# A change to a kernel

A Trainium2 kernel in raw Bass. Each change is traced through the code before it is run; then its result is given, and at the end why.

## The inputs

From the reference program:

~~~python
kernel_name = 'mk_seq_postln_d1_jaxref_r8_88bb48'
~~~

The reference program's inputs, by name, type and shape:

~~~text
L0_attn_X: float32 [8, 256, 256]
L0_attn_ln_g: float32 [256]
L0_attn_ln_b: float32 [256]
L0_attn_Wq: float32 [256, 256]
L0_attn_bq: float32 [256]
L0_attn_Wk: float32 [256, 256]
L0_attn_bk: float32 [256]
L0_attn_Wv: float32 [256, 256]
L0_attn_bv: float32 [256]
L0_attn_Wo: float32 [256, 256]
L0_attn_bo: float32 [256]
L0_ffn_gate_w: float32 [64, 256]
L0_ffn_gate_up_proj: float32 [64, 256, 192]
L0_ffn_down_proj: float32 [64, 96, 256]
L0_ffn_shared_gate_w: float32 [192, 256]
L0_ffn_shared_up_w: float32 [192, 256]
L0_ffn_shared_down_w: float32 [256, 192]
~~~

## The kernel

This version passes the check below. Parts that the changes do not touch are left out, as marked.

~~~python
from contextlib import ExitStack
import numpy as np
import concourse.bass as bass
from concourse import mybir
ALU = mybir.AluOpType
ACT = mybir.ActivationFunctionType
AX = mybir.AxisListType.X
F32 = mybir.dt.float32
BF16 = mybir.dt.bfloat16
U32 = mybir.dt.uint32
P = 128
D = 256
KD = D // P
NB = 8
S = 256
TILES = S // P
NT = NB * TILES
T = NB * S
NH = 16
DH = D // NH
HH = P // DH
E = 64
TOPK = 6
CAP = 64
FI = 96
# ... lines 26 to 29 left out
EPS = 1e-5
Q_SCALE = DH ** -0.5
COPIES = ((0, 3), (3, 2), (5, 1))
STACK = 6 * DH
NEGMAX = 3
# ... lines 35 to 40 left out
ROW = C_DEST + 8
AWAY = 65536.0
CHOOSE_STEPS = 11
# ... lines 44 to 47 left out
def moe_block_kernel(nc, io):
    with ExitStack() as ctx:
        def sb(name, shape, dt=F32):
            return ctx.enter_context(nc.sbuf_tensor(name, shape, dt))
        def sem(name):
            return ctx.enter_context(nc.semaphore(name))
# ... lines 54 to 62 left out
        before = sb("before", [P, P], BF16)
# ... lines 64 to 67 left out
        neg_half = sb("neg_half", [P, TILES])
        own_slot = sb("own_slot", [P, 1])
        wq = sb("wq", [P, KD, D])
        wk = sb("wk", [P, KD, D])
# ... lines 72 to 75 left out
        cols = sb("cols", [P, 8])
# ... lines 77 to 80 left out
        x_all = sb("x_all", [P, NT, D])
        stats1 = sb("stats1", [P, TILES, 6])
        mv1 = sb("mv1", [P, TILES, 2])
        ve1 = sb("ve1", [P, TILES])
        rstd1 = sb("rstd1", [P, TILES])
        xn = sb("xn", [P, TILES, D])
        xnT = sb("xnT", [P, KD, S])
        parts = sb("parts", [P, 4, 3, S], BF16)
        rest = sb("rest", [P, 4, S])
        qs = sb("qs", [STACK + NEGMAX, 2, NH, S], BF16)
        ks = sb("ks", [STACK + NEGMAX, 2, NH, S], BF16)
        vs = sb("vs", [P, 2, TILES, NH, 2 * DH])
        negmax = sb("negmax", [P, TILES, NH])
        negmax_rest = sb("negmax_rest", [P, TILES, NH])
        negmax_part = sb("negmax_part", [P, TILES, 3, NH], BF16)
        negmaxT = sb("negmaxT", [3 * NH, S], BF16)
# ... lines 97 to 105 left out
        row = sb("row", [P, 2, TILES, ROW])
# ... lines 107 to 142 left out
        gxT = z[:].rearrange("p i (k q) -> p i k q", k=KD)
        half_sum = xn[:]
        result = rest[:]
        weights_flat = wgu[:].rearrange("p n e k i -> p (n e k i)")
        routed = weights_flat[:, 0:RRING * TOPK * D].rearrange("p (c j d) -> p c j d", c=RRING, j=TOPK)
        y = weights_flat[:, RRING * TOPK * D:(RRING * TOPK + 4) * D].rearrange("p (c d) -> p c d", c=4)
        psM = [ctx.enter_context(nc.psum_tensor(f"psM{i}", [P, 512], F32)) for i in range(2)]
# ... lines 150 to 155 stand in the diff
        small_in = sem("small_in")
        bias3_in = sem("bias3_in")
        filled = sem("filled")
        x_in = sems("x_in", 3)
        consts = sem("consts")
        pool_step = sem("pool_step")
        setup_v = sem("setup_v")
        route_init = sem("route_init")
        bias_split = sem("bias_split")
        stats1_done = sem("stats1_done")
        mv1_done = sem("mv1_done")
        ve1_done = sem("ve1_done")
        rstd1_done = sem("rstd1_done")
        xn_done = sem("xn_done")
        xT_ps = sem("xT_ps")
        xnT_done = sem("xnT_done")
        qk_ps = sem("qk_ps")
        part1_done = sem("part1_done")
        rest_done = sem("rest_done")
        part2_done = sem("part2_done")
        part3_done = sem("part3_done")
        v_ps = sem("v_ps")
        vs_done = sem("vs_done")
        parts_out = sems("parts_out", 2)
        stack_in = sems("stack_in", 2)
        peak_ps = sem("peak_ps")
        peak_read = sem("peak_read")
        negmax_step = sem("negmax_step")
        negmaxT_ps = sem("negmaxT_ps")
        negmaxT_done = sem("negmaxT_done")
# ... lines 186 to 203 left out
        hraw_done = sem("hraw_done")
# ... lines 205 to 207 left out
        rank_read = sem("rank_read")
# ... lines 209 to 244 left out
        def count(b, per, k):
            it, c = b
            v = per * c + k
            return v if it is None else it * (2 * per) + v
        def count_half(b, per, k):
            it, c = b
            v = per * (c // 2) + k
            return v if it is None else it * per + v
        def wait(eng, s, value):
            if isinstance(value, int) and value <= 0:
                return
            eng.wait_ge(s, value)
        def wait_alone(eng, s, value):
            if isinstance(value, int) and value <= 0:
                return
            eng.wait_ge(s, value)
            if not isinstance(value, int):
                eng.nop(nofuse=True)
        def later(b, n):
            return (b[0], b[1] + n)
        def par(b):
            return b[1] % 2
        def tile_of(b, t):
# ... lines 268 to 274 stand in the diff
                for i in range(2, 4):
                    at(it, i)
            for i in range(NB - 2, NB + 2):
# ... lines 278 to 304 left out
        def nth(p, per, k):
            it, c = p
            v = per * c + k
            return v if it is None else it * (WRING * per) + v
        def nth_slot(p, ring, per, k):
            it, c = p
# ... lines 311 to 314 left out
        def _(sp):
# ... lines 316 to 332 left out
            def stack(b):
                wait_alone(sp, stack_in[par(b)], count_half(b, 16 * 12, 0))
                wait_alone(sp, part3_done, count(b, 2, 2))
                sp.dma_start(parts_d[par(b)].rearrange("m c p t -> p (m c) t"),
                             parts[:].rearrange("p m c t -> p (m c) t")).then_inc(parts_out[par(b)], 16)
                wait_alone(sp, parts_out[par(b)], count_half(b, 16, 16))
                wait_alone(sp, score_ps, count(b, 12, -12))
                src = parts_d[par(b)].rearrange("m c (d h) t -> m (c d) (h t)", h=HH)
                for m in range(2):
                    heads = slice(HH * m, HH * m + HH)
                    for part, (c0, n) in enumerate(COPIES):
                        sp.dma_start(qs[DH * c0:DH * (c0 + n), par(b), heads, :],
                                     src[m, 0:DH * n]).then_inc(stack_in[par(b)], 16)
                        sp.dma_start(ks[DH * c0:DH * (c0 + n), par(b), heads, :],
                                     src[2 + m, DH * part:DH * (part + 1)].unsqueeze(0).broadcast_to(
                                         (n, DH, HH * S))).then_inc(stack_in[par(b)], 16)
            def negmax_rows(b):
                wait_alone(sp, negmaxT_done, count(b, 1, 1))
# ... lines 351 to 357 stand in the diff
                    negmax_rows(m)
            run(sp, step)
            for i in range(2):
                sp.wait_ge(sent[i], 16 * CLEARS + 16 * 6 * TILES * NB // 2)
# ... lines 362 to 398 left out
            for c in range(4):
                sp.wait_ge(out_out[c], 16 * NT // 4)
# ... lines 401 to 406 stand in the diff
            g.memset(upper[:], 0.0).then_inc(pool_step, 1)
            g.memset(neg_half[:], -0.5).then_inc(consts, 1)
# ... lines 409 to 422 left out
                   allow_small_or_imprecise_dtypes=True).then_inc(consts, 1)
            for i in range(2):
# ... lines 425 to 430 stand in the diff
            gu_rows = io["gate_up"].rearrange("(n e) (k p) i -> n p e k i", e=2, p=P)
            dn_rows = io["down"].rearrange("(n e) i d -> n i e d", e=2)
# ... lines 433 to 438 left out
            per_part = T * TOPK // P * D
            for lo in range(0, per_part, 12 * blank):
# ... lines 441 to 451 stand in the diff
                wait(pool, ve2_done, count(b, 1, 1))
                g.tensor_tensor(rstd2[:], ve2[:], neg_half[:], ALU.pow).then_inc(rstd2_done, 1)
            def dispatch(b, t):
                if t == 0:
                    wait_alone(pool, sent[par(b)], count_half(b, 16 * 6 * TILES, 16 * CLEARS))
                    dest = row[:, par(b), :, C_DEST:C_DEST + 8]
                    g.tensor_scalar(dest, dest, float(2 * TOPK * S), None, ALU.add).then_inc(dest_cols, 1)
                    wait_alone(pool, dest_cols, count(b, 1, 1))
                    wait_alone(pool, x1_done, count(b, TILES, TILES))
                    wait_alone(pool, route_step, count(b, ROUTE_STEPS, ROUTE_STEPS))
                for j in range(TOPK):
                    g.indirect_dma_start(
                        out=slots_d, out_offset=bass.IndirectOffsetOnAxis(
# ... lines 465 to 480 stand in the diff
            pool.wait_ge(filled, 16 * fills)
            def scatter(p):
# ... lines 483 to 490 left out
            for n in range(NT):
                i = n % 2
                pool.wait_ge(mv3_done, n + 1)
                g.tensor_scalar(ve3[:, i:i + 1], mv3[:, i, 1:2], EPS, None, ALU.add).then_inc(ve3_done, 1)
                pool.wait_ge(ve3_done, n + 1)
                g.tensor_tensor(rstd3[:, n % 4:n % 4 + 1], ve3[:, i:i + 1], neg_half[:, 0:1], ALU.pow).then_inc(
                    rstd3_done, 1)
        @block.scalar
        def _(act):
            s = nc.scalar
            act.wait_ge(small_in, 32)
            def transpose_out(b):
# ... lines 503 to 530 stand in the diff
                        wait(act, pv_ps, count(b, 4, max(grp - 1, 0)))
                    s.activation(probs[:, grp % 2, 512 * j:512 * (j + 1)], psE[u % 2][:],
                                 ACT.Exp).then_inc(exp_done, 1)
            def negmax_out(b):
                wait(act, negmaxT_ps, count(b, 1, 1))
# ... lines 536 to 542 stand in the diff
                s.copy(x1T[:].rearrange("p k t -> p (k t)"), psG[0][:]).then_inc(x1T_done, 1)
            def gate_out(b):
                for t in range(TILES):
                    wait(act, gate_ps, count(b, 2, t + 1))
                    wait(act, route_step, count(b, ROUTE_STEPS, 0))
                    s.copy(logits[:, t], psG[1 - t][:, 0:E]).then_inc(logits_done, 1)
                    s.copy(hraw[:, bass.ds(tile_of(b, t), 1)].rearrange("p o n -> p (o n)"),
                           psG[1 - t][:, E:E + 2 * SI]).then_inc(hraw_done, 1)
            def keep_x1(b):
                wait(act, x1_done, count(b, TILES, TILES))
                s.copy(x_all[:, bass.ds(tile_of(b, 0), TILES)], row[:, par(b), :, 0:D]).then_inc(x1_kept, 1)
# ... lines 554 to 577 stand in the diff
                wait(act, h_done, count(b, TILES, t - 1))
                s.activation(h_gate[:, t], hraw[:, bass.ds(tile_of(b, t), 1), 0:SI].rearrange("p o n -> p (o n)"),
                             ACT.Silu).then_inc(h_silu, 1)
            def shared_T(b, t):
                wait(act, hT_ps, count(b, TILES, t + 1))
                wait(act, sd_ps, count(b, TILES, t - 1))
                s.copy(hT[:, t].rearrange("p c q -> p (c q)"), psM[t][0:FI, 0:2 * P]).then_inc(hT_done, 1)
            tile_steps(act, shared, shared_T)
            def rows_T(p):
# ... lines 587 to 589 left out
                s.copy(gxT[:, i].rearrange("p k q -> p (k q)"), psG[i][:, 0:D]).then_inc(gT_done, 1)
            def gates(p):
# ... lines 592 to 594 left out
                s.activation(gate[:, i], psO[i][:, 0:FI], ACT.Silu).then_inc(silu_done, 1)
            def outputs_high(p):
# ... lines 597 to 599 left out
                s.activation(eo[CAP:2 * CAP, c], psE[i][CAP:2 * CAP, 0:D], ACT.Copy,
                             scale=gx[CAP:2 * CAP, c, bass.ds(nth(p, 2, C_PROB + 1), 1)]).then_inc(eo_high, 1)
# ... lines 602 to 612 left out
            for n in range(NT):
# ... lines 614 to 616 left out
                s.activation(result[:, n % 4], y[:, n % 4], ACT.Identity, bias=shift3[:, i:i + 1],
                             scale=rstd3[:, n % 4:n % 4 + 1]).then_inc(result_done, 1)
# ... lines 619 to 627 stand in the diff
            v.tensor_scalar(cols[:, 4:6], cols[:, 4:6], Q_SCALE, None, ALU.mult).then_inc(setup_v, 1)
            rest_row = bias_rest[:]
            v.tensor_copy(bias_part[:, 0], bias_row[:]).then_inc(bias_split, 1)
            dve.wait_ge(bias_split, 1)
            v.tensor_tensor(rest_row, bias_row[:], bias_part[:, 0], ALU.subtract).then_inc(bias_split, 1)
# ... lines 633 to 635 left out
            v.tensor_tensor(rest_row, rest_row, bias_part[:, 1], ALU.subtract).then_inc(bias_split, 1)
            dve.wait_ge(bias_split, 4)
            v.tensor_copy(bias_part[:, 2], rest_row).then_inc(bias_split, 1)
            dve.wait_ge(consts, 10)
# ... lines 640 to 682 stand in the diff
                wait(dve, negmaxT_ps, count(b, 1, 0))
                v.tensor_copy(negmax_part[:, :, 0], negmax[:]).then_inc(negmax_step, 1)
                wait(dve, negmax_step, count(b, 4, 1))
                v.tensor_tensor(negmax_rest[:], negmax[:], negmax_part[:, :, 0], ALU.subtract).then_inc(
# ... lines 687 to 690 left out
                v.tensor_tensor(negmax_part[:, :, 2], negmax_rest[:], negmax_part[:, :, 1],
                                ALU.subtract).then_inc(negmax_step, 1)
            SUM_ROWS = [DH + i % DH for i in range(2 * DH)]
            def normalise(b, grp):
                if grp == 0:
                    wait_alone(dve, wo_ps, count(b, 1, 0))
                wait_alone(dve, pv_ps, count(b, 4, grp + 1))
                v.stream_shuffle(rowsum[:], psO[grp % 2][:, 0:S], SUM_ROWS).then_inc(rowsum_done, 1)
                wait(dve, rowsum_done, count(b, 4, grp + 1))
                v.reciprocal(rinv[:], rowsum[:]).then_inc(rinv_done, 1)
                wait(dve, rinv_done, count(b, 4, grp + 1))
                v.tensor_tensor(oT[:, grp], psO[grp % 2][:, 0:S], rinv[:], ALU.mult).then_inc(oT_done, 1)
            def norm_mid(b):
                wait(dve, wo_ps, count(b, 1, 1))
                v.tensor_tensor(z[:], psG[0][:].rearrange("p (t d) -> p t d", t=TILES), x_tiles(b),
                                ALU.add).then_inc(z_done, 1)
                wait(dve, z_done, count(b, 1, 1))
                for t in range(TILES):
                    v.bn_stats(stats2[:, t], z[:, t]).then_inc(stats2_done, 1)
                wait_alone(dve, stats2_done, count(b, TILES, TILES))
                for t in range(TILES):
                    v.bn_aggr(mv2[:, t], stats2[:, t]).then_inc(mv2_done, 1)
            def norm_mid_end(b):
                wait(dve, rstd2_done, count(b, 1, 1))
                wait(dve, sent[par(b)], count_half(b, 16 * 6 * TILES, 16 * CLEARS))
                wait(dve, x1_kept, count(b, 1, -1))
                for t in range(TILES):
                    v.tensor_scalar(row[:, par(b), t, 0:D], z[:, t], mv2[:, t, 0:1], rstd2[:, t:t + 1],
                                    ALU.subtract, ALU.mult).then_inc(x1_done, 1)
            def route_signals(b, done):
                def chained(ins):
                    done[0] += 1
                    ins.then_inc(route_step, 1)
                    wait_alone(dve, route_step, count(b, ROUTE_STEPS, done[0]))
                def loose(ins):
                    done[0] += 1
                    ins.then_inc(route_step, 1)
                return chained, loose
            def choose(b):
                r = row[:, par(b)]
                chained, loose = route_signals(b, [0])
# ... lines 732 to 737 left out
                chained(v.reciprocal(linv[:], lsum[:]))
                chained(v.tensor_tensor(r[:, :, C_PROB:C_PROB + E], lexp[:],
                                        linv[:].unsqueeze(2).broadcast_to((P, TILES, E)), ALU.mult))
                loose(v.max(top8[:, 0], r[:, 0, C_PROB:C_SENT + SENT]))
                chained(v.max(top8[:, 1], r[:, 1, C_PROB:C_SENT + SENT]))
                loose(v.match_replace(left[:, 0], top8[:, 0], r[:, 0, C_PROB:C_SENT + SENT], -1.0))
                chained(v.match_replace(left[:, 1], top8[:, 1], r[:, 1, C_PROB:C_SENT + SENT], -1.0))
                chained(v.tensor_scalar(chosen[:], left[:, :, 0:E], 0.0, None, ALU.is_lt))
                loose(v.tensor_tensor(earlier[:, 1], earlier[:, 0], chosen[:, 0], ALU.add))
            def place(b):
                r = row[:, par(b)]
                chained, loose = route_signals(b, [CHOOSE_STEPS])
                wait(dve, rank_ps, count(b, 1, 1))
                rank = psG[1][:, 0:TILES * E].rearrange("p (t e) -> p t e", t=TILES)
                loose(v.scalar_tensor_tensor(kept[:], rank, float(CAP), chosen[:], ALU.is_lt, ALU.mult))
                v.tensor_tensor(slot[:], rank, slot_base[:], ALU.add).then_inc(rank_read, 1)
                wait_alone(dve, rank_read, count(b, 1, 2))
                loose(v.tensor_tensor(earlier[:, 0], earlier[:, 1], chosen[:, 1], ALU.add))
                chained(v.tensor_tensor(slot[:], slot[:], kept[:], ALU.mult))
                loose(v.max(r[:, 0, C_SLOT:C_SLOT + 8], slot[:, 0]))
                chained(v.max(r[:, 1, C_SLOT:C_SLOT + 8], slot[:, 1]))
# ... lines 759 to 790 stand in the diff
            dve.wait_ge(x1_kept, NB)
            def shared(b, t):
                wait(dve, h_silu, count(b, TILES, t + 1))
                wait(dve, hT_ps, count(b, TILES, t - 1))
                v.tensor_tensor(h[:, t], h_gate[:, t],
                                hraw[:, bass.ds(tile_of(b, t), 1), SI:2 * SI].rearrange("p o n -> p (o n)"),
                                ALU.mult).then_inc(h_done, 1)
            def shared_out(b, t):
                wait(dve, sd_ps, count(b, TILES, t + 1))
                v.tensor_tensor(x_tiles(b, t), psE[t][:, 0:D], x_tiles(b, t), ALU.add).then_inc(sh_done, 1)
            tile_steps(dve, shared, shared_out)
            def destinations(p):
                c = p[1] % GRING
                wait_alone(dve, slots_in[c], nth_slot(p, GRING, 16, 16))
                v.tensor_scalar(own_slot[:], own_slot[:], float(P), None, ALU.add).then_inc(dest_step, 1)
# ... lines 806 to 847 left out
            for n in range(NT):
# ... lines 849 to 854 left out
                v.tensor_tensor(y[:, n % 4], psE[i][:, 0:D], half_sum[:, i], ALU.add).then_inc(y_done, 1)
                dve.wait_ge(y_done, n + 1)
                v.bn_stats(stats3[:, i], y[:, n % 4]).then_inc(stats3_done, 1)
                dve.wait_ge(stats3_done, n + 1)
                v.bn_aggr(mv3[:, i], stats3[:, i]).then_inc(mv3_done, 1)
# ... lines 860 to 863 left out
        def _(pe):
            mm = nc.tensor.matmul
# ... lines 866 to 911 stand in the diff
                               ks[0:STACK, i, 4 * u + j, 0:P], start=j == 0, stop=False, skip_group_check=True)
                        out, mask = bank[:].rearrange("p (h k) -> p h k", h=4), (P, 4, P)
                    else:
                        for j in range(2):
                            mm(bank[:, j * S:(j + 1) * S], qs[0:STACK, i, 2 * (u - 4) + j, P:S],
                               ks[0:STACK, i, 2 * (u - 4) + j, :], start=j == 0, stop=False,
                               skip_group_check=True)
# ... lines 919 to 932 stand in the diff
                i = par(b)
                grp, j = divmod(u, 3)
                if u == 0:
                    wait(pe, negmax_in[i], count_half(b, 48, 48))
                wait(pe, exp_done, count(b, 12, max(u - 1, 0)))
                for n in range(2 if j < 2 else 4):
                    h_, width, q0 = (4 * grp + 2 * j + n, S, 0) if j < 2 else (4 * grp + n, P, P)
                    keys = slice(0, P) if j < 2 else slice(P, S)
                    mm(psE[u % 2][:, n * width:(n + 1) * width], ks[:, i, h_, keys], qs[:, i, h_, q0:S],
                       start=n == 0, stop=False, skip_group_check=True)
                out = psE[u % 2][:].rearrange("p (h q) -> p h q", h=2 if j < 2 else 4)[:, :, 0:P]
                mm(out, ident_bf[:], lower[:].unsqueeze(1).broadcast_to((P, 2 if j < 2 else 4, P)), start=False,
                   stop=True, skip_group_check=True).then_inc(score_ps, 1)
            def weighted(b, grp):
# ... lines 947 to 952 stand in the diff
                    mm(bank[32 * j:32 * j + 32, 0:S], vs[:, i, 0, 4 * grp + j], probs[:, grp % 2, j * S:(j + 1) * S],
                       start=True, stop=False, skip_group_check=True)
                for j in range(4):
                    ins = mm(bank[32 * j:32 * j + 32, P:S], vs[:, i, 1, 4 * grp + j],
# ... lines 957 to 971 stand in the diff
                ins = mm(out, ones_bf[0:3, :], bias3[:, 1], start=False, stop=True)
                if t == TILES - 1:
                    ins.then_inc(wo_ps, 1)
            def x1_T(b):
                wait(pe, x1_done, count(b, TILES, TILES))
                for k in range(KD):
                    for t in range(TILES):
                        ins = nc.tensor.transpose(psG[0][:, k * S + t * P:k * S + (t + 1) * P],
                                                  row[:, par(b), t, k * P:(k + 1) * P], ident[:])
                ins.then_inc(x1T_ps, 1)
            def gate_project(b, f, r):
                wait(pe, x1T_done, count(b, 1, 1))
                if f:
                    wait(pe, vs_done, count(f, 1, 1))
                elif r:
                    wait(pe, rank_read, count(r, 1, 2))
                for t in range(TILES):
                    for k in range(KD):
# ... lines 990 to 1041 stand in the diff
            def shared_T(b, t):
                wait(pe, h_done, count(b, TILES, t + 1))
                wait(pe, hT_done, count(b, TILES, t - 1))
                for c in range(2):
                    ins = nc.tensor.transpose(psM[t][0:FI, c * P:(c + 1) * P], h[:, t, c * FI:(c + 1) * FI],
                                              ident[:])
                ins.then_inc(hT_ps, 1)
            def shared_down(b, t):
                wait(pe, hT_done, count(b, TILES, t + 1))
                wait(pe, sh_done, count(b, TILES, t - 1))
                for c in range(2):
                    ins = mm(psE[t][:, 0:D], hT[:, t, c], wsd[:, c], start=c == 0, stop=c == 1)
                ins.then_inc(sd_ps, 1)
# ... lines 1055 to 1061 left out
            def rows_T(p):
# ... lines 1063 to 1065 left out
                for k in range(KD):
                    ins = nc.tensor.transpose(psG[i][:, k * P:(k + 1) * P], gx[:, c, k * P:(k + 1) * P], ident[:])
                ins.then_inc(gT_ps, 1)
            def gate_up(p):
# ... lines 1070 to 1073 left out
                for k in range(KD):
                    for e in range(2):
                        ins = mm(psO[i][CAP * e:CAP * (e + 1), 0:2 * FI], gxT[:, i, k, CAP * e:CAP * (e + 1)],
# ... lines 1077 to 1083 left out
            def down(p):
# ... lines 1085 to 1088 left out
                for e in range(2):
                    ins = mm(psE[i][CAP * e:CAP * (e + 1), 0:D], hidT[:, i, CAP * e:CAP * (e + 1)], wdn[:, c, e],
# ... lines 1091 to 1104 left out
            for n in range(NT):
# ... lines 1106 to 1112 left out
                for j in range(3):
                    ins = mm(psE[i][:, 0:D], ident[:], routed[:, c, j], start=False, stop=j == 2)
# ... lines 1115 to 1145 left out
~~~

## The check

Each version is built for the chip and then run in the instruction-level simulator with its race detector on. The run must end, and the outputs must be finite and agree with the reference within bounds. A version can fail by a data race, a semaphore race, a deadlock, NaN or inf, wrong values, a read of memory that it has not written, or a refusal by the build. The simulator fills memory that was never written with NaN and refuses most reads of bytes that still belong to an earlier tile. The race detector takes semaphore waits and drains, with what follows from them, as order. Queue order serves between TensorE's matmuls and transposes, except in the row-tile case below; on another engine it does not order a compute instruction's write after an earlier compute instruction's read, whatever the distance. It also counts as data races, when nothing orders them, two engines on one PSUM bank and 32-partition quadrant, reads included; two matmuls from different row tiles of one tiling mode into one bank and quadrant; and two Pool instructions in which different Q7 cores both read or both write the same 16 partitions, the cores being counted from each operand's start partition. A wait on an engine's compute instruction covers its earlier compute instructions. Most reads of SBUF or PSUM bytes last written under another tensor's name are refused, padding included.

## Change 1, to the kernel above

~~~diff
--- before.py
+++ after.py
@@ -150,6 +150,8 @@
         psE = [ctx.enter_context(nc.psum_tensor(f"psE{i}", [P, 512], F32)) for i in range(2)]
         psO = [ctx.enter_context(nc.psum_tensor(f"psO{i}", [P, 512], F32)) for i in range(2)]
         psG = [ctx.enter_context(nc.psum_tensor(f"psG{i}", [P, 512], F32)) for i in range(2)]
+        qk_bank = [psG[1], psO[0]]
+        peak_bank = [psM[0], psM[1], psE[0], psE[1]]
         wq_in = sem("wq_in")
         wkv_in = sem("wkv_in")
         weights_in = sem("weights_in")
@@ -268,7 +270,7 @@
             return count(b, TILES, t)
         def run(eng, step):
             def at(it, i):
-                step(*[(it, b) if 0 <= b < NB else None for b in (i + 1, i, i - 1, i - 2, i + 2)])
+                step(*[(it, b) if 0 <= b < NB else None for b in (i + 1, i, i - 1, i - 2)])
             for i in range(-1, 2):
                 at(None, i)
             with eng.Fori(0, 2) as it:
@@ -351,7 +353,7 @@
                 for c in range(3):
                     sp.dma_start(qs[STACK + c:STACK + c + 1, par(b)],
                                  negmaxT[NH * c:NH * (c + 1), :]).then_inc(negmax_in[par(b)], 16)
-            def step(f, m, a, r, n):
+            def step(f, m, a, r):
                 if f:
                     stack(f)
                 if m:
@@ -401,6 +403,11 @@
         @block.gpsimd
         def _(pool):
             g = nc.gpsimd
+            def power_in(b):
+                wait_alone(pool, mv1_done, count(b, TILES, TILES))
+                g.tensor_scalar(ve1[:], mv1[:, :, 1], EPS, None, ALU.add).then_inc(ve1_done, 1)
+                wait(pool, ve1_done, count(b, 1, 1))
+                g.tensor_tensor(rstd1[:], ve1[:], neg_half[:], ALU.pow).then_inc(rstd1_done, 1)
             g.memset(zeros[:], 0.0).then_inc(pool_step, 1)
             g.memset(ident[:], 0.0).then_inc(pool_step, 1)
             g.memset(before[:], 1.0).then_inc(pool_step, 1)
@@ -425,6 +432,7 @@
                 g.iota(row[:, i, :, C_DEST:C_DEST + 8], [[TOPK * P, TILES], [1, 8]],
                        base=1 + (i - 2) * TOPK * S, channel_multiplier=TOPK,
                        allow_small_or_imprecise_dtypes=True).then_inc(consts, 1)
+            power_in((None, 0))
             flat = slots_d.rearrange("(p n) r -> p (n r)", p=P)
             for i in range(NSLOT // P // 4):
                 pool.dma_start(flat[:, i * 4 * ROW:(i + 1) * 4 * ROW], zeros[:]).then_inc(sent[i % 2], 16)
@@ -441,11 +449,6 @@
                 pool.dma_start(flat[:, lo:lo + 12 * blank].rearrange("p (n w) -> p n w", w=blank),
                                zeros[:, 0:blank].unsqueeze(1).broadcast_to((P, 12, blank))).then_inc(filled, 16)
             fills = per_part // (12 * blank)
-            def power_in(b):
-                wait_alone(pool, mv1_done, count(b, TILES, TILES))
-                g.tensor_scalar(ve1[:], mv1[:, :, 1], EPS, None, ALU.add).then_inc(ve1_done, 1)
-                wait(pool, ve1_done, count(b, 1, 1))
-                g.tensor_tensor(rstd1[:], ve1[:], neg_half[:], ALU.pow).then_inc(rstd1_done, 1)
             def power_mid(b):
                 wait_alone(pool, mv2_done, count(b, TILES, TILES))
                 g.tensor_scalar(ve2[:], mv2[:, :, 1], EPS, None, ALU.add).then_inc(ve2_done, 1)
@@ -465,16 +468,14 @@
                             ap=slot_idx[:, par(b), t, j:j + 1], axis=0),
                         in_=row[:, par(b), t, :], in_offset=None, bounds_check=NSLOT - 1,
                         oob_is_err=False).then_inc(sent[par(b)], 16)
-            def step(f, m, a, r, n):
-                if r:
-                    dispatch(r, 0)
+            def step(f, m, a, r):
+                if f and (f[0] is not None or f[1] > 0):
+                    power_in(f)
                 if a:
                     power_mid(a)
                 if r:
+                    dispatch(r, 0)
                     dispatch(r, 1)
-                if n:
-                    power_in(n)
-            power_in((None, 0))
             for i in range(2):
                 pool.wait_ge(sent[i], 16 * CLEARS)
             run(pool, step)
@@ -503,28 +504,29 @@
                 wait(act, xT_ps, count(b, 1, 1))
                 wait(act, v_ps, count(b, 1, 0))
                 for k in range(KD):
-                    s.activation(xnT[:, k], psG[0][:, k * S:(k + 1) * S], ACT.Identity,
+                    s.activation(xnT[:, k], psM[0][:, k * S:(k + 1) * S], ACT.Identity,
                                  bias=cols[:, 2 + k:3 + k], scale=cols[:, k:k + 1]).then_inc(xnT_done, 1)
-            def split_qk(b):
-                if b[0] is None and b[1] == 0:
-                    act.wait_ge(setup_v, 4)
-                before_b = later(b, -1)
-                if before_b[0] is not None or before_b[1] >= 0:
-                    wait(act, parts_out[par(before_b)], count_half(before_b, 16, 16))
-                for i in range(2):
-                    wait(act, qk_ps, count(b, 2, i + 1))
-                    for m in range(2):
-                        s.activation(parts[:, 2 * i + m, 0], psG[1 - i][:, m * S:(m + 1) * S], ACT.Identity,
-                                     bias=cols[:, 4 + 2 * i + m:5 + 2 * i + m]).then_inc(part1_done, 1)
-                    wait(act, rest_done, count(b, 4, 2 * i + 2))
-                    s.copy(parts[:, 2 * i:2 * i + 2, 1], rest[:, 2 * i:2 * i + 2]).then_inc(part2_done, 1)
+            def part1(b, i):
+                if i == 0:
+                    if b[0] is None and b[1] == 0:
+                        act.wait_ge(setup_v, 3)
+                    before_b = later(b, -1)
+                    if before_b[0] is not None or before_b[1] >= 0:
+                        wait(act, parts_out[par(before_b)], count_half(before_b, 16, 16))
+                wait(act, qk_ps, count(b, 2, i + 1))
+                for m in range(2):
+                    s.activation(parts[:, 2 * i + m, 0], qk_bank[i][:, m * S:(m + 1) * S], ACT.Identity,
+                                 bias=cols[:, 4 + 2 * i + m:5 + 2 * i + m]).then_inc(part1_done, 1)
+            def part2(b, i):
+                wait(act, rest_done, count(b, 4, 2 * i + 2))
+                s.copy(parts[:, 2 * i:2 * i + 2, 1], rest[:, 2 * i:2 * i + 2]).then_inc(part2_done, 1)
             def values(b):
                 wait(act, v_ps, count(b, 1, 1))
                 wait(act, pv_ps, count(b, 4, -4))
                 s.copy(vs[:, par(b), :, :, 0:DH],
                        psG[1][:].rearrange("p (t h d) -> p t h d", t=TILES, h=NH)).then_inc(vs_done, 1)
-            def exponents(b):
-                for u in range(12):
+            def exponents(b, lo, hi):
+                for u in range(lo, hi):
                     grp, j = divmod(u, 3)
                     wait(act, score_ps, count(b, 12, u + 1))
                     if j == 0:
@@ -536,7 +538,7 @@
                 prev = later(b, -1)
                 if prev[0] is not None or prev[1] >= 0:
                     wait(act, negmax_in[par(prev)], count_half(prev, 48, 48))
-                s.copy(negmaxT[:], psG[1][0:3 * NH, 0:S // 2].bitcast(BF16)).then_inc(negmaxT_done, 1)
+                s.copy(negmaxT[:], psO[1][0:3 * NH, 0:S // 2].bitcast(BF16)).then_inc(negmaxT_done, 1)
             def x1T_out(b):
                 wait(act, x1T_ps, count(b, 1, 1))
                 wait(act, gate_ps, count(b, 2, 0))
@@ -554,24 +556,30 @@
             def router_exp(b):
                 wait(act, route_step, count(b, ROUTE_STEPS, 2))
                 s.activation(lexp[:], lexp[:], ACT.Exp).then_inc(lexp_done, 1)
-            def step(f, m, a, r, n):
+            def step(f, m, a, r):
+                if r:
+                    router_exp(r)
+                if a:
+                    exponents(a, 0, 8)
                 if f:
                     transpose_out(f)
                 if r:
-                    router_exp(r)
+                    keep_x1(r)
+                if a:
+                    exponents(a, 8, 12)
                 if f:
-                    split_qk(f)
-                if a:
-                    exponents(a)
-                if f:
-                    values(f)
+                    part1(f, 0)
+                    part1(f, 1)
+                    part2(f, 0)
                 if a:
                     x1T_out(a)
-                    gate_out(a)
+                if f:
+                    part2(f, 1)
+                    values(f)
                 if m:
                     negmax_out(m)
                 if a:
-                    keep_x1(a)
+                    gate_out(a)
             run(act, step)
             act.wait_ge(hraw_done, NT)
             def shared(b, t):
@@ -619,9 +627,20 @@
         @block.vector
         def _(dve):
             v = nc.vector
+            def x_tiles(b, t=None):
+                if t is None:
+                    return x_all[:, bass.ds(tile_of(b, 0), TILES)]
+                return x_all[:, bass.ds(tile_of(b, t), 1)].rearrange("p o d -> p (o d)")
+            def stats_in(b):
+                wait(dve, x_in[min(b[1], 2)], 16)
+                for t in range(TILES):
+                    v.bn_stats(stats1[:, t], x_tiles(b, t)).then_inc(stats1_done, 1)
+                wait_alone(dve, stats1_done, count(b, TILES, TILES))
+                for t in range(TILES):
+                    v.bn_aggr(mv1[:, t], stats1[:, t]).then_inc(mv1_done, 1)
+            stats_in((None, 0))
             v.memset(wo[:], 0.0).then_inc(setup_v, 1)
             v.memset(vs[:], 1.0).then_inc(setup_v, 1)
-            v.memset(ks[STACK:STACK + NEGMAX], 1.0).then_inc(setup_v, 1)
             v.memset(earlier[:], 0.0).then_inc(route_init, 1)
             v.memset(row[:, :, :, C_SENT:C_SENT + SENT], 2.0).then_inc(rank_read, 1)
             dve.wait_ge(small_in, 32)
@@ -640,43 +659,31 @@
             v.tensor_copy(ident_bf[:], ident[:]).then_inc(setup_v, 1)
             dve.wait_ge(wq_in, 16)
             v.tensor_scalar(wq[:], wq[:], Q_SCALE, None, ALU.mult).then_inc(setup_v, 1)
-            def x_tiles(b, t=None):
-                if t is None:
-                    return x_all[:, bass.ds(tile_of(b, 0), TILES)]
-                return x_all[:, bass.ds(tile_of(b, t), 1)].rearrange("p o d -> p (o d)")
-            def stats_in(b):
-                wait(dve, x_in[min(b[1], 2)], 16)
-                for t in range(TILES):
-                    v.bn_stats(stats1[:, t], x_tiles(b, t)).then_inc(stats1_done, 1)
-                wait_alone(dve, stats1_done, count(b, TILES, TILES))
-                for t in range(TILES):
-                    v.bn_aggr(mv1[:, t], stats1[:, t]).then_inc(mv1_done, 1)
             def norm_in(b):
                 wait(dve, rstd1_done, count(b, 1, 1))
                 wait(dve, xT_ps, count(b, 1, 0))
                 for t in range(TILES):
                     v.tensor_scalar(xn[:, t], x_tiles(b, t), mv1[:, t, 0:1], rstd1[:, t:t + 1],
                                     ALU.subtract, ALU.mult).then_inc(xn_done, 1)
-            def split_qk(b):
-                for i in range(2):
-                    for m in range(2):
-                        mm = 2 * i + m
-                        wait(dve, part1_done, count(b, 4, 2 * i + 2))
-                        v.scalar_tensor_tensor(rest[:, mm], psG[1 - i][:, m * S:(m + 1) * S],
-                                               cols[:, 4 + mm:5 + mm], parts[:, mm, 0], ALU.add,
-                                               ALU.subtract).then_inc(rest_done, 1)
-                    wait(dve, part2_done, count(b, 2, i + 1))
-                    two = slice(2 * i, 2 * i + 2)
-                    v.tensor_tensor(parts[:, two, 2], rest[:, two], parts[:, two, 1],
-                                    ALU.subtract).then_inc(part3_done, 1)
+            def rest_of(b, i):
+                for m in range(2):
+                    mm = 2 * i + m
+                    wait(dve, part1_done, count(b, 4, 2 * i + 2))
+                    v.scalar_tensor_tensor(rest[:, mm], qk_bank[i][:, m * S:(m + 1) * S],
+                                           cols[:, 4 + mm:5 + mm], parts[:, mm, 0], ALU.add,
+                                           ALU.subtract).then_inc(rest_done, 1)
+            def part3(b, i):
+                wait(dve, part2_done, count(b, 2, i + 1))
+                two = slice(2 * i, 2 * i + 2)
+                v.tensor_tensor(parts[:, two, 2], rest[:, two], parts[:, two, 1], ALU.subtract).then_inc(part3_done, 1)
             def maxima(b, lo, hi):
                 for u in range(lo, hi):
                     wait(dve, peak_ps, count(b, 12, u + 1))
                     if u < 4:
-                        out, src = negmax[:, 0, 4 * u:4 * u + 4], psM[u % 2][:].rearrange("p (h k) -> p h k", h=4)
+                        out, src = negmax[:, 0, 4 * u:4 * u + 4], peak_bank[u % 4][:].rearrange("p (h k) -> p h k", h=4)
                     else:
                         w = u - 4
-                        out, src = negmax[:, 1, 2 * w:2 * w + 2], psM[u % 2][:].rearrange("p (h k) -> p h k", h=2)
+                        out, src = negmax[:, 1, 2 * w:2 * w + 2], peak_bank[u % 4][:].rearrange("p (h k) -> p h k", h=2)
                     v.tensor_reduce(out, src, AX, ALU.max, negate=True).then_inc(peak_read, 1)
             def negmax_split(b):
                 wait(dve, peak_read, count(b, 12, 12))
@@ -759,32 +766,40 @@
                 chained(v.tensor_scalar(away[:], r[:, :, C_SLOT:C_SLOT + 8], 0.0, AWAY, ALU.is_equal, ALU.mult))
                 loose(v.scalar_tensor_tensor(slot_idx[:, par(b)], r[:, :, C_SLOT:C_SLOT + 8], -1.0, away[:],
                                              ALU.add, ALU.add))
-            def step(f, m, a, r, n):
+            def step(f, m, a, r):
                 if f:
+                    if f[0] is not None or f[1] > 0:
+                        stats_in(f)
                     norm_in(f)
+                if f and f[0] is None and f[1] == 0:
+                    v.memset(ks[STACK:STACK + NEGMAX], 1.0).then_inc(setup_v, 1)
                 if r:
                     choose(r)
-                if f:
-                    split_qk(f)
-                if r:
-                    place(r)
                 if a:
                     for grp in range(4):
                         normalise(a, grp)
                 if m:
-                    maxima(m, 0, 6)
+                    maxima(m, 0, 4)
                 if a:
                     norm_mid(a)
                 if m:
-                    maxima(m, 6, 9)
+                    maxima(m, 4, 6)
+                if f:
+                    rest_of(f, 0)
+                if r:
+                    place(r)
                 if a:
                     norm_mid_end(a)
                 if m:
+                    maxima(m, 6, 9)
+                if f:
+                    part3(f, 0)
+                    rest_of(f, 1)
+                if m:
                     maxima(m, 9, 12)
                     negmax_split(m)
-                if n:
-                    stats_in(n)
-            stats_in((None, 0))
+                if f:
+                    part3(f, 1)
             dve.wait_ge(route_init, 1)
             dve.wait_ge(rank_read, 1)
             run(dve, step)
@@ -866,46 +881,50 @@
             pe.wait_ge(consts, 10)
             def transpose_in(b):
                 wait(pe, xn_done, count(b, TILES, TILES))
-                wait(pe, rest_done, count(b, 4, 0))
-                wait(pe, hraw_done, count(b, TILES, -2 * TILES))
+                wait(pe, peak_read, count(b, 12, -12))
                 for k in range(KD):
                     for t in range(TILES):
-                        ins = nc.tensor.transpose(psG[0][:, k * S + t * P:k * S + (t + 1) * P],
+                        ins = nc.tensor.transpose(psM[0][:, k * S + t * P:k * S + (t + 1) * P],
                                                   xn[:, t, k * P:(k + 1) * P], ident[:])
                 ins.then_inc(xT_ps, 1)
-            def project(b):
-                if b[0] is None and b[1] == 0:
-                    pe.wait_ge(setup_v, 6)
-                    pe.wait_ge(wkv_in, 32)
-                    pe.wait_ge(bias3_in, 48)
-                wait(pe, xnT_done, count(b, KD, KD))
-                for i, (w, bank) in enumerate(((wq, psG[1]), (wk, psG[0]))):
-                    if i == 0:
-                        wait(pe, negmaxT_done, count(b, 1, -1))
-                        if b[0] is None and b[1] == 1:
-                            pe.wait_ge(vs_done, 1)
-                    for m in range(2):
-                        for k in range(KD):
-                            ins = mm(bank[:, m * S:(m + 1) * S], w[:, k, m * P:(m + 1) * P], xnT[:, k],
-                                     start=k == 0, stop=k == KD - 1)
-                    ins.then_inc(qk_ps, 1)
-            def values(b, r):
+            def project(b, i, a, r):
+                if i == 0:
+                    if b[0] is None and b[1] == 0:
+                        pe.wait_ge(setup_v, 5)
+                        pe.wait_ge(wkv_in, 32)
+                        pe.wait_ge(bias3_in, 48)
+                    wait(pe, xnT_done, count(b, KD, KD))
+                    if r:
+                        wait(pe, rank_read, count(r, 1, 2))
+                    else:
+                        wait(pe, vs_done, count(b, 1, 0))
+                elif not a:
+                    wait(pe, rest_done, count(b, 4, 0))
+                w, bank = (wq, wk)[i], qk_bank[i]
+                for m in range(2):
+                    for k in range(KD):
+                        ins = mm(bank[:, m * S:(m + 1) * S], w[:, k, m * P:(m + 1) * P], xnT[:, k],
+                                 start=k == 0, stop=k == KD - 1)
+                ins.then_inc(qk_ps, 1)
+            def values(b):
                 wait(pe, rest_done, count(b, 4, 2))
-                if r:
-                    wait(pe, rank_read, count(r, 1, 2))
                 for t in range(TILES):
                     for k in range(KD):
                         mm(psG[1][:, t * D:(t + 1) * D], xnT[:, k, t * P:(t + 1) * P], wv[:, k],
                            start=k == 0, stop=False)
                     ins = mm(psG[1][:, t * D:(t + 1) * D], ones_bf[0:3, :], bias3[:, 0], start=False, stop=True)
                 ins.then_inc(v_ps, 1)
-            def peak(b, lo, hi):
+            def peak(b, lo, hi, f=None):
                 i = par(b)
                 if lo == 0:
                     wait(pe, stack_in[i], count_half(b, 16 * 12, 16 * 12))
+                    if b[0] is None and b[1] == 0:
+                        pe.wait_ge(setup_v, 6)
+                    if f:
+                        wait(pe, xnT_done, count(f, KD, KD))
                 for u in range(lo, hi):
-                    wait(pe, peak_read, count(b, 12, u - 1))
-                    bank = psM[u % 2]
+                    wait(pe, peak_read, count(b, 12, max(u - 3, 0)))
+                    bank = peak_bank[u % 4]
                     if u < 4:
                         for j in range(4):
                             mm(bank[:, j * P:(j + 1) * P], qs[0:STACK, i, 4 * u + j, 0:P],
@@ -919,14 +938,12 @@
                         out, mask = bank[:].rearrange("p (h k) -> p h k", h=2)[:, :, P:S], (P, 2, P)
                     mm(out, ident_bf[:], upper[:].unsqueeze(1).broadcast_to(mask), start=False, stop=True,
                        skip_group_check=True).then_inc(peak_ps, 1)
-            def negmax_T(b, a, f):
+            def negmax_T(b, a):
                 wait_alone(pe, negmax_step, count(b, 4, 4))
-                if a:
-                    wait_alone(pe, hraw_done, count(a, TILES, 1))
-                elif f:
-                    wait_alone(pe, vs_done, count(f, 1, 1))
+                if not a:
+                    wait(pe, negmaxT_done, count(b, 1, 0))
                 for t in range(TILES):
-                    ins = nc.tensor.transpose(psG[1][0:3 * NH, t * P // 2:(t + 1) * P // 2].bitcast(BF16),
+                    ins = nc.tensor.transpose(psO[1][0:3 * NH, t * P // 2:(t + 1) * P // 2].bitcast(BF16),
                                               negmax_part[:, t].rearrange("p c h -> p (c h)"), ident_bf[:])
                 ins.then_inc(negmaxT_ps, 1)
             def scores(b, u):
@@ -947,6 +964,8 @@
                 i, bank = par(b), psO[grp % 2]
                 if grp == 0:
                     wait(pe, vs_done, count(b, 1, 1))
+                    if b[0] is not None or b[1] + 2 <= NB:
+                        wait(pe, rest_done, count(b, 4, 8))
                 wait(pe, exp_done, count(b, 12, 3 * grp + 3))
                 wait(pe, oT_done, count(b, 4, max(grp - 1, 0)))
                 for j in range(4):
@@ -957,15 +976,12 @@
                              probs[:, grp % 2, 1024 + j * P:1024 + (j + 1) * P], start=False, stop=True,
                              skip_group_check=True)
                 ins.then_inc(pv_ps, 1)
-            def out_project(b, f, t):
+            def out_project(b, t):
                 if t == 0:
                     if b[0] is None and b[1] == 0:
                         pe.wait_ge(weights_in, 16 * 6)
                     wait(pe, oT_done, count(b, 4, 4))
-                    if f:
-                        wait(pe, rest_done, count(f, 4, 4))
-                    else:
-                        wait(pe, hraw_done, count(b, TILES, 0))
+                    wait(pe, hraw_done, count(b, TILES, 0))
                 out = psG[0][:, t * D:(t + 1) * D]
                 for grp in range(4):
                     mm(out, oT[:, grp, t * P:(t + 1) * P], wo[:, grp], start=grp == 0, stop=False)
@@ -990,52 +1006,52 @@
                         ins = mm(psG[1 - t][:, 0:E + 2 * SI], x1T[:, k, t * P:(t + 1) * P], wgate[:, k],
                                  start=k == 0, stop=k == KD - 1)
                     ins.then_inc(gate_ps, 1)
-            def rank(b, f):
+            def rank(b):
                 wait(pe, route_step, count(b, ROUTE_STEPS, CHOOSE_STEPS))
-                if f:
-                    wait(pe, rest_done, count(f, 4, 2))
-                else:
-                    wait(pe, negmaxT_done, min(b[1] + 2, NB))
-                    wait(pe, hraw_done, count(b, TILES, 1))
+                wait(pe, hraw_done, count(b, TILES, 1))
                 out = psG[1][:, 0:TILES * E]
                 mm(out, before[:], chosen[:].rearrange("p t e -> p (t e)"), start=True, stop=False)
                 mm(out, ones_bf[:], earlier[:].rearrange("p t e -> p (t e)"), start=False,
                    stop=True).then_inc(rank_ps, 1)
-            def step(f, m, a, r, n):
-                if f:
-                    transpose_in(f)
-                    project(f)
+            def step(f, m, a, r):
                 if a:
-                    scores(a, 0)
-                    scores(a, 1)
-                if r:
-                    rank(r, f)
-                if a:
-                    for u in range(2, 12):
+                    for u in range(12):
                         scores(a, u)
                         if u in (4, 7, 10):
                             weighted(a, (u - 4) // 3)
+                        if u == 4 and f:
+                            transpose_in(f)
+                        if u == 7 and r:
+                            rank(r)
                     weighted(a, 3)
+                else:
+                    if f:
+                        transpose_in(f)
+                    if r:
+                        rank(r)
+                if m:
+                    peak(m, 0, 4, f)
+                if a:
+                    out_project(a, 0)
+                    out_project(a, 1)
                 if f:
-                    values(f, r)
-                if m:
-                    peak(m, 0, 4)
-                if a:
-                    out_project(a, f, 0)
+                    project(f, 0, a, r)
                 if m:
                     peak(m, 4, 6)
-                if a:
-                    out_project(a, f, 1)
+                if f:
+                    project(f, 1, a, r)
                 if m:
                     peak(m, 6, 9)
                 if a:
                     x1_T(a)
                 if m:
                     peak(m, 9, 12)
+                if f:
+                    values(f)
+                if m:
+                    negmax_T(m, a)
                 if a:
                     gate_project(a, f, r)
-                if m:
-                    negmax_T(m, a, f)
             run(pe, step)
             pe.wait_ge(peak_read, 12 * NB)
             pe.wait_ge(exp_done, 12 * NB)
~~~

### Trace

1. Hunks in order.
 - Bank lists: `qk_bank = [psG[1], psO[0]]`, `peak_bank = [psM[0], psM[1], psE[0], psE[1]]`.
 - `run`: the step loses its fifth argument `n`; SP's signature follows.
 - Pool: `power_in` moves up and its first call precedes the clears; the step becomes power_in(f), power_mid(a), dispatch(r, 0), dispatch(r, 1).
 - ACT: xT is read from psM[0]; `split_qk` becomes `part1`/`part2`; negmaxT is read from psO[1]; exponents are cut at 8; the step is reordered.
 - DVE: `stats_in` moves to the front; the ks memset moves after `norm_in` of block 0; `split_qk` becomes `rest_of`/`part3`; maxima use four banks; the step is reordered.
 - PE: `transpose_in` goes to psM[0], `project` is split per matrix, `values` loses its rank wait, `peak` uses four banks, `negmax_T` goes to psO[1], `weighted` gains a rest_done wait, `rank` loses two waits, and the step is reordered.

2. Schedule. `at(it, i)` gives f=i+1, m=i, a=i-1, r=i-2. Trip i=-1 has f=0. Trip i=0 has f=1, m=0. Trip i=1 has f=2, m=1, a=0. Trip i=2, the first in the loop, has f=3, m=2, a=1, r=0. Trips 2 to 5 come from the loop, 6 to 9 after it.

3. Setup counts. Does `act.wait_ge(setup_v, 3)` cover cols? The order of increments is wo, vs, cols, so cols is the third; ident_bf is 4, wq is 5, and the ks memset is 6. PE waits 5 in `project` of block 0 and 6 in `peak` of block 0. Rows STACK to STACK+2 of ks are disjoint from the DMA rows 0 to 95. The early `power_in((None, 0))` reads neg_half, written by Pool's own memset; the `ve1_done` wait, on a later Pool instruction, covers it.

4. psM[0] as xT bank. `transpose_in(f)` waits peak_read 12(f-1), so all maxima of blocks up to f-2 are read; block f-1's peak comes later on PE. `peak(m, 0, 4, f)` waits xnT_done of f, so ACT's reads of psM[0] are over. For u=4, `max(u - 3, 0)` = 1 asks for the first read of psM[0]. This closes.

5. psE as peak bank. Peak u=2 writes psE[0] after `weighted(a, 3)`, which waits exp_done 12(a+1), so all score reads are done. Next step's scores(0) writes psE[0] behind negmax_in, which follows negmaxT_done, negmax_step, and hence all 12 peak reads. This closes.

6. psO. `project(f, 1)` writes psO[0] after `out_project`, which waits oT_done 4(a+1). `weighted` group 0 then waits rest_done 4a+8, which is blocks 0 to a+1; block a+1 was the previous trip's f. The guard `b[1] + 2 <= NB` keeps this to blocks that exist. `negmax_T` on psO[1] is later than the oT_done wait too, and the next writer of psO[1] sits behind negmax_in. These close.

7. Trips -1 to 1 on the queues. Can trip i=1 finish? r is absent, so `project(2, 0)` waits `vs_done, count(b, 1, 0)` = 2, given by ACT in trips -1 and 0. PE then issues peak(4,6), `project(2, 1)`, peak(6,9), `x1_T(0)`. DVE runs normalise, maxima 0-4, norm_mid, maxima 4-6, rest_of(2,0), norm_mid_end, maxima 6-9, part3, rest_of(2,1); each awaited item is issued by PE or ACT without needing a later DVE item. ACT's part2(2,0) needs rest_done 10, two of which rest_of(2,0) adds. The trip drains.

8. Trip i=2, PE. With a=1 the order is scores with transpose_in(3) after u=4 and rank(0) after u=7, weighted(1,3), peak(2, 0, 4), out_project, then `project(f, 0, a, r)`. rank(0) waits route_step CHOOSE_STEPS (11) from `choose(0)` and hraw_done 1; choose is early on DVE, router_exp is first on ACT, so rank passes. `project` meets
 `if r: wait(pe, rank_read, count(r, 1, 2))`.
 With it=0, c=0 this is 0·2 + 0 + 2 = 2.

9. Who raises rank_read to 2? `v.memset(row[..., C_SENT...], 2.0).then_inc(rank_read, 1)` gives 1, matching `dve.wait_ge(rank_read, 1)`. The second comes from `place(0)`: `v.tensor_tensor(slot[:], rank, slot_base[:], ALU.add).then_inc(rank_read, 1)`. So the wait needs `place(0)` of this very trip. That is a fair dependency if DVE reaches `place` independently of `project(3, 0)`.

10. Trip i=2, DVE. The new step reads norm_in(3), choose(0), normalise(1), maxima(2, 0, 4), norm_mid(1), then `maxima(m, 4, 6)`, then `rest_of(f, 0)`, then `place(r)`. maxima at u=4 waits peak_ps count(2, 12, 5). On PE, `peak(m, 4, 6)` is issued after `project(f, 0, a, r)`. So DVE waits for a PE matmul queued behind a PE wait that only DVE's later `place(0)` satisfies. Does PE's reordering rescue it? The Trainium skill's TensorE page says only LDWEIGHTS is pulled ahead; matmuls stay in program order, so peak u=4 cannot overtake.

11. A second edge of the same cycle: even past maxima, `rest_of(3, 0)` waits part1_done, ACT's `part1(3, 0)` waits qk_ps, and qk_ps comes from `project(3, 0)`, itself held on rank_read. Both items precede `place(0)` on DVE. In the earlier version DVE ran `place(r)` before any maxima and the first rank_read wait on PE was in `values`, after projecting; that order is gone.

12. Could another engine raise rank_read? The printed increments are the memset and `place` only. The semaphore list shows one `rank_read`, and DVE's own `wait_alone(dve, rank_read, count(b, 1, 2))` in `place` expects exactly one increment per block on top of the initial one. Nothing else supplies the 2.

13. Weighing. Bank moves, counts and setup waits close. The cycle PE `project(3, 0)` → DVE `place(0)` → DVE `maxima(2, 4, 6)` → PE `peak(2, 4, 6)` behind `project(3, 0)` exists on every schedule at the first trip where f and r are both present. Trips -1 to 1 show no earlier fault in the printed lines. The forecast is that the run stops there with PE and DVE waiting on each other.

Verdict before the run: it deadlocks (chance of passing: 3 in 100).

### Result

The version deadlocked.

~~~text
DeadlockException: Deadlock detected!
simulate(): machine quiescent with 24 timeline(s) still parked — deadlock:
  Core 0: PE waits for DVE, DVE waits for PE.
  The program has branches, so an instruction said to be still to come may never run.
  Core 0: PE is stuck at I-4785 (Matmult, kernel.py:906): rank_read (Sem160) is 1 and must be >= 2. DVE I-2681 (TensorTensor, kernel.py:760) would add 1, but comes 7 instructions after I-2668, where DVE is stuck; 5 more instructions would add to it.
  Core 0: DVE is stuck at I-2668 (TensorReduce, kernel.py:687): peak_ps (Sem132) is 28 and must be >= 29. PE I-4748 (Matmult, kernel.py:939) adds 1 on each pass of its loo
~~~

## Trying a fix

Steps 8 to 11 found it: PE's rank_read 1 of 2 is `project(f, 0, a, r)`; DVE's peak_ps 28 of 29 is block 2's u=4. Putting `place(r)` before both `maxima(m, 4, 6)` and `rest_of(f, 0)` would break both edges; moving only PE's projection would leave step 11's edge.

~~~diff
--- before.py
+++ after.py
@@ -783,10 +783,10 @@
                 if a:
                     norm_mid(a)
+                if r:
+                    place(r)
                 if m:
                     maxima(m, 4, 6)
                 if f:
                     rest_of(f, 0)
-                if r:
-                    place(r)
                 if a:
                     norm_mid_end(a)
~~~

`place(r)` needs rank_ps, which PE raises after `scores` u=7, ahead of `out_project` and `project(f, 0, a, r)`; `norm_mid(a)` needs only `out_project`. So rank_read reaches 2 without a held matmul, and peak u=4 follows. No count changes. psG[1] passes from `rank` to `place`, then to the projection, through rank_read. The risk is a race or wait hidden behind the first full trip, or in the left-out tail; the printed orders appear to close. Chance of passing: 88 in 100.

The patched version passed the check.

The run confirms that DVE can pass `place(r)` before `maxima(m, 4, 6)`, and that the order which the fix relies on holds to the end; it was not run on a chip. The patch cures the fault. It gives up the change's placing of `place(r)` after `rest_of(f, 0)`: all of `place` now precedes both calls, though of `place` PE's `project(f, 0, a, r)` awaits just the rank_read increment. By the printed waits, the call placed directly before `maxima(m, 0, 4)` would break the cycle too; that was not run.

## Why change 1 failed

The deciding rule comes from the code's waits and the Trainium skill's TensorE page: matmuls stay in program order, and only LDWEIGHTS is pulled ahead. Before the change DVE ran `place(r)` ahead of every maximum, and PE's first rank_read wait stood in `values`, behind both projections. A chip would hang too (not run); the skill's debugging page lists unsatisfiable waits as a cause.

The trace in hindsight. The forecast of the deadlock was right, and steps 8 to 10 decided it.

One clause of step 7 is false: not every item that DVE awaits there is issued by PE or ACT. `norm_mid_end` also waits on rstd2_done, which Pool raises, and on `sent`, which the DMAs that Pool issues raise; `norm_in`, which the step does not list, waits on Pool's rstd1_done. Once past its wait for the clears before `run`, Pool needs from DVE only mv1_done and mv2_done for these, which DVE gives earlier, so the step's conclusion stands.

Step 11's second edge, `rest_of(3, 0)` through `part1(3, 0)` to the same projection, is real but was not reached, because DVE stops earlier. The patched version lacks it: `place(r)` precedes `rest_of(f, 0)`. The doubt in step 12, whether another increment could arrive, is settled by the message, which names the `slot` add as the next one. The closures in steps 3 to 7 agree with the patched version passing, since the patch moves only `place(r)` and leaves their lines alone.

To carry over. When a reordering of per-engine steps puts a new wait on one in-order engine, find the increment that meets it and check that nothing ahead of that increment on its own engine needs work queued behind the wait, beginning with the first trip in which the wait and its increment both occur.
